# A change to a kernel

A Trainium2 kernel in raw Bass. Each change is traced through the code before it is run; then its result is given, and at the end why.

## The inputs

From the reference program:

~~~python
kernel_name = 'mk_dlrm_tower_d1_rec_r8_f7c4b3'
~~~

The reference program's inputs, by name, type and shape:

~~~text
r_dense_t: float32 [2048, 256]
ids: int32 [2048, 26]
tbl_0: float32 [12500, 64]
tbl_1: float32 [1250, 64]
tbl_2: float32 [125000, 64]
tbl_3: float32 [12500, 64]
tbl_4: float32 [1000, 64]
tbl_5: float32 [12500, 64]
tbl_6: float32 [1000, 64]
tbl_7: float32 [12500, 64]
tbl_8: float32 [125000, 64]
tbl_9: float32 [1000, 64]
tbl_10: float32 [1000, 64]
tbl_11: float32 [1000, 64]
tbl_12: float32 [1000, 64]
tbl_13: float32 [125000, 64]
tbl_14: float32 [12500, 64]
tbl_15: float32 [1250, 64]
tbl_16: float32 [1000, 64]
tbl_17: float32 [1250, 64]
tbl_18: float32 [1250, 64]
tbl_19: float32 [12500, 64]
tbl_20: float32 [12500, 64]
tbl_21: float32 [1000, 64]
tbl_22: float32 [12500, 64]
tbl_23: float32 [1000, 64]
tbl_24: float32 [1250, 64]
tbl_25: float32 [1250, 64]
W_top1: float32 [768, 512]
b_top1: float32 [512]
W_top2: float32 [512, 256]
b_top2: float32 [256]
W_top3: float32 [256, 1]
L0_rec_Wd: float32 [128, 256]
L0_rec_gd: float32 [128]
L0_rec_bd: float32 [128]
L0_rec_Ws: float32 [128, 64]
L0_rec_gs: float32 [128]
L0_rec_bs: float32 [128]
L0_rec_Wsi: float32 [32, 26]
L0_rec_gsi: float32 [32]
L0_rec_bsi: float32 [32]
L0_rec_Wl: float32 [512, 528]
L0_rec_gl: float32 [512]
L0_rec_bl: float32 [512]
~~~

## The kernel

This version passes the check below. Parts that the changes do not touch are left out, as marked.

~~~python
from contextlib import ExitStack
import numpy as np
import concourse.bass as bass
from concourse import mybir
F32 = mybir.dt.float32
I32 = mybir.dt.int32
ALU = mybir.AluOpType
ACT = mybir.ActivationFunctionType
AX = mybir.AxisListType
P = 128
B = 2048
NS = 26
D = 64
E = 128
PR = 32
MAXD = 512
KEEP = 384
DD = 256
H1, H2 = 512, 256
EPS = 1e-5
UNIT = 128
NU = B // UNIT
BLK = 64
TILES = BLK * NS // P
COLS = 2 * D
SUP = 256
NSUP = B // SUP
GRP = 16
ZC = PR + 2
C0 = 2
CZ = C0 + ZC
LOW = PR // 2
SLOTS = 7
ROW_LO = 3
ROW_HI = 5
SPLIT = LOW * ROW_LO
# ... lines 37 to 39 left out
DB = 4
GROUPS = ((0, 4), (4, 7), (7, 10), (10, 13))
PIECES = ((0, 3), (3, 5), (5, 7))
def first_sample(t):
    return P * t // NS
def mix_pieces(h):
    out = []
    for t in range(GRP * NS * h // P, (GRP * NS * (h + 1) - 1) // P + 1):
        lo = max(GRP * h, first_sample(t))
# ... lines 49 to 61 stand in the diff
def unit(s, lag):
    c = s - lag
    return c // 4 if c >= 0 and c % 4 == 0 and c // 4 < NU else None
# ... lines 65 to 87 stand in the diff
            return ctx.enter_context(nc.sbuf_tensor(name, shape, dt))
        def ps(name):
            return ctx.enter_context(nc.psum_tensor(name, [P, 512], F32))
        def sem(name):
            return ctx.enter_context(nc.semaphore(name))
        ids = sb("ids", [P, NU * 2 * TILES], I32)
# ... lines 94 to 102 left out
        mixrows = sb("mixrows", [P, TILES, PR])
        mixmask = sb("mixmask", [P, TILES, 6])
        mix_w = sb("mix_w", [P, TILES, 6, PR])
        cvec = sb("cvec", [P, PR])
        biasc = sb("biasc", [P, PR])
# ... lines 108 to 112 left out
        b1c, b2c, w3c = vecs[:, 12:16], vecs[:, 16:18], vecs[:, 18:20]
        gq = sb("gq", [P, SLOTS])
        half = sb("half", [P, SLOTS])
        bq = sb("bq", [P, QS])
        wdt = sb("wdt", [P, 2, E])
        wz = sb("wz", [P, SLOTS, MAXD])
        w1 = sb("w1", [P, KT1, H1])
        w2 = sb("w2", [P, 4, H2])
        sel = sb("sel", [P, 4, P])
# ... lines 122 to 124 left out
        wsib = prod[:, :, :].rearrange("p t c -> p (t c)")[:, 0:PR * NS].rearrange("p (v n) -> p v n", n=NS)
# ... lines 126 to 132 left out
        zbig = sb("zbig", [P, 2, CZ, 32])
        wfull = sb("wfull", [P, QS, MAXD])
        zs = sb("zs", [P, 4, SLOTS, 32])
        zr = sb("zr", [P, SLOTS, P])
        zt = sb("zt", [P, 3, SUP])
        h1 = sb("h1", [P, 4, SUP])
        h2 = sb("h2", [P, 2, SUP])
        wx = h1[:, 0:2, :].rearrange("p c b -> p (c b)")
        zn = sb("zn", [P, KEEP])
        part = sb("part", [P, MAXD])
# ... lines 143 to 146 left out
        dense = sb("dense", [P, DB, 2, SUP])
# ... lines 148 to 154 left out
        yrow = sb("yrow", [1, SUP])
        bank_t, bank_g, bank_u = ps("bank_t"), ps("bank_g"), ps("bank_u")
        bank_y = [ps("bank_y0"), ps("bank_y1")]
        bank_z = ps("bank_z")
        bank_h, bank_m = ps("bank_h"), ps("bank_m")
        last_banks = (bank_t, bank_u, bank_y[0], bank_y[1])
# ... lines 161 to 163 left out
        dense_in = [sem(f"dense_in{c}") for c in range(DB)]
        pre_v, pre_p, pre_a = sem("pre_v"), sem("pre_p"), sem("pre_a")
        late_v, late_p, part_ok, ones_ok = sem("late_v"), sem("late_p"), sem("part_ok"), sem("ones_ok")
        turned, embt_ok, grammed, prod_ok = sem("turned"), sem("embt_ok"), sem("grammed"), sem("prod_ok")
        var_ok, vclip_ok, std_ok, rstd_ok, scaled = (
            sem("var_ok"), sem("vclip_ok"), sem("std_ok"), sem("rstd_ok"), sem("scaled"))
        mixed, u_ok, projected = sem("mixed"), sem("u_ok"), sem("projected")
        y_ok, sq_ok, ssum_ok, sstd_ok, srs_ok, t_ok = (
            sem("y_ok"), sem("sq_ok"), sem("ssum_ok"), sem("sstd_ok"), sem("srs_ok"), sem("t_ok"))
        xcol_ok, z_done, zc_ok, sumcol_ok = sem("xcol_ok"), sem("z_done"), sem("zc_ok"), sem("sumcol_ok")
        zs_in, zr_ok = [sem("zs_in0"), sem("zs_in1")], sem("zr_ok")
        flat_done, hst_ok, hmv_ok, hstd_ok, hrs_ok, zn_ok = (
            sem("flat_done"), sem("hst_ok"), sem("hmv_ok"), sem("hstd_ok"), sem("hrs_ok"), sem("zn_ok"))
        znt_done, zt_ok = sem("znt_done"), sem("zt_ok")
        top1_done, h1_ok = sem("top1_done"), sem("h1_ok")
        last_done = sem("last_done")
        top2_done, h2_ok, top3_done, y_out = sem("top2_done"), sem("h2_ok"), sem("top3_done"), sem("y_out")
        x_done, xst_ok, xmv_ok, xstd_ok, xrs_ok, xn_ok, xt_done, xs_ok, sx_done, sx_ok = (
            sem("x_done"), sem("xst_ok"), sem("xmv_ok"), sem("xstd_ok"), sem("xrs_ok"), sem("xn_ok"),
            sem("xt_done"), sem("xs_ok"), sem("sx_done"), sem("sx_ok"))
        stored = sem("stored")
        N_SMALL = 9
        N_LATE = 7
        def after(eng, s, value):
            if value > 0:
                eng.wait_ge(s, value)
        block = ctx.enter_context(nc.Block())
        @block.gpsimd
        def _(pool):
            pool.wait_ge(ids_ok, 1)
            for u in range(NU):
# ... lines 195 to 200 stand in the diff
                            pool.indirect_dma_start(
                                emb[:, e, t, D * a:D * a + D], None, x_in["tables"],
                                bass.IndirectOffsetOnAxis(ap=ids[:, col:col + 1], axis=0),
                            ).then_inc(emb_in[e][c], 16)
        @block.sync
        def _(sp):
            def load_dense(i):
                after(sp, top1_done, 2 * (i - DB) + 2)
                sp.dma_start(dense[:, i % DB, :, :], x_in["dense"][:, :, SUP * i:SUP * i + SUP]
                             ).then_inc(dense_in[i % DB], 16)
            sp.dma_start(ids[:, :], x_in["ids"]).then_inc(ld_ids, 16)
            sp.dma_start(row0[:, :], x_in["row0"]).then_inc(ld_ids, 16)
            sp.dma_start(wt2[0:D, :], x_in["wst"]).then_inc(ld_small, 16)
            sp.dma_start(wt2[D:P, :], x_in["wst"]).then_inc(ld_small, 16)
            sp.dma_start(eye[:, :], x_in["eye"]).then_inc(ld_small, 16)
            sp.dma_start(gsb[:, :], x_in["gs"].partition_broadcast(P)).then_inc(ld_small, 16)
            sp.dma_start(vecs[:, :], x_in["vecs"]).then_inc(ld_small, 16)
            sp.dma_start(wdt[:, :, :], x_in["wdt"]).then_inc(ld_small, 16)
            sp.dma_start(mixrows[:, :, :], x_in["mixrows"]).then_inc(ld_small, 16)
            sp.dma_start(mixmask[:, :, :], x_in["mixmask"]).then_inc(ld_small, 16)
            sp.dma_start(wsib, x_in["wsi"].partition_broadcast(P)).then_inc(ld_small, 16)
            load_dense(0)
            sp.dma_start(wfull[:, :, :], x_in["wfull"]).then_inc(ld_late, 16)
            sp.dma_start(bq[:, :], x_in["bq"]).then_inc(ld_late, 16)
            sp.dma_start(wz[:, :, :], x_in["wrows"]).then_inc(ld_late, 16)
            sp.dma_start(gq[:, :], x_in["gq"]).then_inc(ld_late, 16)
            sp.dma_start(half[:, :], x_in["half"]).then_inc(ld_late, 16)
            sp.dma_start(wx, x_in["wx"]).then_inc(ld_late, 16)
            sp.dma_start(sel[:, :, :], x_in["sel"]).then_inc(ld_late, 16)
            for i in range(1, DB):
                load_dense(i)
            sp.dma_start(w1[:, :, :], x_in["w1"]).then_inc(ld_mlp, 16)
            sp.dma_start(w2[:, :, :], x_in["w2"]).then_inc(ld_mlp, 16)
            def move_products(u):
                b = u % 2
# ... lines 236 to 242 stand in the diff
                    sp.dma_start(zs[SPLIT:P, j], zbig[high:end, b, 1:1 + ROW_HI * SLOTS, :]
                                 ).then_inc(zs_in[b], 16)
            for s in range(STEPS):
# ... lines 246 to 252 stand in the diff
        @block.tensor
        def _(pe):
            pe.wait_ge(pre_v, 3)
            pe.transpose(bank_t[:, 0:P], wt2[:, :], eye[:, :]).then_inc(pre_p, 1)
            pe.wait_ge(pre_a, 1)
            pe.matmul(bank_u[:, 0:D], wc2[:, :], wc2[:, 0:D], start=True, stop=True).then_inc(pre_p, 1)
            pe.wait_ge(pre_a, 3)
            def turn(u, k):
                e, (t0, t1) = u % EB, GROUPS[k]
                pe.wait_ge(emb_in[e][k], 16 * 2 * (t1 - t0) * (u // EB + 1))
                after(pe, embt_ok, 4 * u + k)
                for t in range(t0, t1):
                    mm = pe.transpose(bank_t[:, P * (t - t0):P * (t - t0) + P], emb[:, e, t, :], eye[:, :])
                mm.then_inc(turned, 1)
# ... lines 267 to 274 stand in the diff
                                   start=True, stop=True)
                mm.then_inc(grammed, 1)
            def mix(u, h):
                e = u % EB
                pieces = mix_pieces(h)
                if u == 0 and h == 0:
                    pe.wait_ge(pre_v, 9)
                pe.wait_ge(scaled, 4 * u + h + 1)
                after(pe, u_ok, 4 * u + h)
                for c, (t, lo, cnt) in enumerate(pieces):
                    o = PR * (lo - GRP * h)
                    w0 = PR * (lo - first_sample(t))
                    mm = pe.matmul(
                        bank_u[:, o:o + PR * cnt], emb[:, e, t, :],
                        mix_w[:, t, :, :].rearrange("p s v -> p (s v)")[:, w0:w0 + PR * cnt],
                        start=(c == 0), stop=(c == len(pieces) - 1), skip_group_check=True)
                mm.then_inc(mixed, 1)
            def project(u, h):
                pe.wait_ge(u_ok, 4 * u + h + 1)
                after(pe, y_ok, 2 * (4 * u + h))
                for a in range(2):
                    q = slice(D * a, D * a + D)
                    mm = pe.matmul(bank_y[a][:, :], proj[q, :], us[q, h % 2, :], start=True, stop=True)
                mm.then_inc(projected, 1)
            def products(u, h):
                pe.wait_ge(t_ok, 4 * u + h + 1)
                pe.wait_ge(xcol_ok, u + 1)
                after(pe, zc_ok, 4 * u + h)
                for g in range(2 * GRP // 4):
                    for j in range(4):
                        one = tt[:, u % 2, 2 * GRP * h + 4 * g + j, :]
                        mm = pe.matmul(bank_z[PR * j:PR * j + PR, ZC * g:ZC * g + ZC], one[:, C0:ZC], one,
                                       start=True, stop=True)
                mm.then_inc(z_done, 1)
            def flat(u, piece):
                s0, s1 = PIECES[piece]
                if piece == 0:
# ... lines 312 to 318 stand in the diff
                if s1 == SLOTS:
                    mm.then_inc(flat_done, 1)
            def turn_z(u):
                pe.wait_ge(zn_ok, u + 1)
                for c in range(3):
                    mm = pe.transpose(bank_h[:, P * c:P * c + P], zn[:, P * c:P * c + P], eye[:, :])
                mm.then_inc(znt_done, 1)
            def top1(j, piece):
                if piece == 0:
                    pe.wait_ge(zt_ok, 2 * j + 2)
                    pe.wait_ge(sx_ok, min(j + 3, NSUP))
                    after(pe, y_out, j)
                    if j == 0:
                        pe.wait_ge(ld_mlp, 32)
                if piece == 2:
                    pe.wait_ge(h1_ok, 2 * j + 1)
                for c in ((0,), (1,), (2, 3))[piece]:
                    for t in (3, 4, 0, 1, 2):
                        rhs = zt[:, t, :] if t < 3 else dense[:, j % DB, t - 3, :]
                        mm = pe.matmul(bank_m[:, SUP * (c % 2):SUP * (c % 2) + SUP],
                                       w1[:, t, P * c:P * c + P], rhs, start=(t == 3), stop=(t == 2))
                if piece > 0:
# ... lines 341 to 359 stand in the diff
                after(pe, y_out, j)
                for c in range(2):
                    for t in range(4):
                        mm = pe.matmul(bank_m[:, SUP * c:SUP * c + SUP], w2[:, t, P * c:P * c + P],
                                       h1[:, t, :], start=(t == 0), stop=(t == 3))
                mm.then_inc(top2_done, 1)
            def top3(j):
                pe.wait_ge(h2_ok, j + 1)
                for c in range(2):
                    mm = pe.matmul(bank_m[0:1, 0:SUP], w3c[:, c:c + 1], h2[:, c, :],
                                   start=(c == 0), stop=(c == 1))
                mm.then_inc(top3_done, 1)
            def dense_x(i):
# ... lines 373 to 380 stand in the diff
                                       wdt[:, c, :], start=(c == 0), stop=(c == 1))
                mm.then_inc(x_done, 1)
            def turn_x(i):
                pe.wait_ge(xn_ok, 2 * i + 2)
                for a in range(2):
                    mm = pe.transpose(bank_m[:, P * a:P * a + P], xb[:, a, :], eye[:, :])
                mm.then_inc(xt_done, 1)
            def sum_x(i):
                pe.wait_ge(xs_ok, i + 1)
# ... lines 390 to 439 stand in the diff
                if u is not None:
                    turn_z(u)
# ... lines 442 to 450 stand in the diff
            A = nc.scalar.activation
            act.wait_ge(pre_p, 1)
            act.copy(wc2[:, :], bank_t[:, 0:P]).then_inc(pre_a, 1)
            act.wait_ge(pre_p, 2)
            act.wait_ge(ones_ok, 1)
            act.mul(gram_w[0:D, 0:D], bank_u[0:D, 0:D], 1.0 / E).then_inc(pre_a, 1)
            act.mul(gram_w[D:P, D:P], bank_u[D:P, 0:D], 1.0 / E).then_inc(pre_a, 1)
            def rows_out(u, k):
                act.wait_ge(turned, 4 * u + k + 1)
                after(act, grammed, 4 * u + k - 1)
                w = P * (GROUPS[k][1] - GROUPS[k][0])
                act.copy(embt[:, k % 2, 0:w], bank_t[:, 0:w]).then_inc(embt_ok, 1)
            def root_e(u, k):
                act.wait_ge(vclip_ok, 4 * u + k + 1)
                c = slice(2 * GROUPS[k][0], 2 * GROUPS[k][1])
                A(std[:, c], var[:, c], ACT.Sqrt).then_inc(std_ok, 1)
            def mixed_out(u, h):
                act.wait_ge(mixed, 4 * u + h + 1)
                after(act, projected, 4 * u + h - 1)
                act.copy(us[:, h % 2, :], bank_u[:, :]).then_inc(u_ok, 1)
            def squares(u, h):
                act.wait_ge(y_ok, 2 * (4 * u + h) + 2)
                after(act, ssum_ok, 4 * u + h)
                A(sq[:, :, :], tt[:, u % 2, 2 * GRP * h:2 * GRP * h + 2 * GRP, C0:ZC], ACT.Square
                  ).then_inc(sq_ok, 1)
            def root_s(u, h):
                act.wait_ge(ssum_ok, 4 * u + h + 1)
                A(sstd[:, h % 2, :], ssum[:, h % 2, :], ACT.Sqrt, bias=epsc[:, 0:1], scale=1.0 / PR
                  ).then_inc(sstd_ok, 1)
            def products_out(u, h):
                act.wait_ge(z_done, 4 * u + h + 1)
                if h == 0:
                    after(act, zs_in[u % 2], 8 * 16 * (u // 2))
                act.copy(zbig[:, u % 2, C0:CZ, 8 * h:8 * h + 8],
                         bank_z[:, 0:8 * ZC].rearrange("p (g c) -> p c g", c=ZC)).then_inc(zc_ok, 1)
            def z_rows(u):
                act.wait_ge(zs_in[u % 2], 8 * 16 * (u // 2 + 1))
                after(act, flat_done, u)
                act.copy(zr[:, :, :].rearrange("p s (j g) -> p s j g", j=4),
                         zs[:, :, :, :].rearrange("p j s g -> p s j g")).then_inc(zr_ok, 1)
            def xcol(u):
                act.wait_ge(xs_ok, u // 2 + 1)
                after(act, z_done, 4 * (u - 1))
                act.copy(tt[:, u % 2, :, 0], xs[:, UNIT * (u % 2):UNIT * (u % 2) + UNIT]).then_inc(xcol_ok, 1)
            def place_sum_x(u):
                act.wait_ge(sx_ok, u // 2 + 1)
                after(act, zs_in[u % 2], 8 * 16 * (u // 2))
                for j in range(4):
                    rows = slice(PR * j, PR * j + PR)
                    ins = act.copy(zbig[rows, u % 2, 0, :], xsum[rows, u % 2, j, :])
                ins.then_inc(sumcol_ok, 1)
            def root_x(i):
                act.wait_ge(xmv_ok, i + 1)
                A(xstd[:, :], xmv[:, :, 1], ACT.Sqrt, bias=epsc[:, 0:1]).then_inc(xstd_ok, 1)
            def gains_x(i):
                act.wait_ge(xt_done, i + 1)
                after(act, sx_done, i)
                after(act, xcol_ok, 2 * i)
                A(xs[:, :].rearrange("p (a g j) -> p a j g", a=2, j=4),
                  bank_m[:, 0:SUP].rearrange("p (a j g) -> p a j g", a=2, j=4),
                  ACT.Identity, scale=gdcol, bias=bdcol).then_inc(xs_ok, 1)
            def sum_x_out(i):
                act.wait_ge(sx_done, i + 1)
                after(act, sumcol_ok, 2 * i)
                act.copy(xsum[:, :, :, :], bank_m[:, SUP:2 * SUP].rearrange("p (a g j) -> p a j g", a=2, j=4)
                         ).then_inc(sx_ok, 1)
            def root_h(u):
                act.wait_ge(hmv_ok, u + 1)
                A(hstd[:, :], hmv[:, 1:2], ACT.Sqrt, bias=epsc[:, 0:1]).then_inc(hstd_ok, 1)
            def gains_z(u):
                act.wait_ge(znt_done, u + 1)
                if u % 2 == 0:
                    after(act, top1_done, u)
                for c in range(3):
                    ins = A(zt[:, c, P * (u % 2):P * (u % 2) + P], bank_h[:, P * c:P * c + P], ACT.Identity,
                            scale=glc[:, c:c + 1], bias=blc[:, c:c + 1])
                ins.then_inc(zt_ok, 1)
            def relu1(j, pair):
                act.wait_ge(top1_done, 2 * j + pair + 1)
                if pair == 0:
                    after(act, top2_done, j)
                for c in (2 * pair, 2 * pair + 1):
# ... lines 533 to 544 stand in the diff
                for c in range(2):
                    ins = A(h2[:, c, :], bank_m[:, SUP * c:SUP * c + SUP], ACT.Relu,
                            bias=b2c[:, c:c + 1])
                ins.then_inc(h2_ok, 1)
            def store_y(j):
                act.wait_ge(top3_done, j + 1)
                after(act, stored, 16 * j)
                act.copy(yrow[:, :], bank_m[0:1, 0:SUP]).then_inc(y_out, 1)
                act.wait_ge(y_out, j + 1)
                act.dma_start(out[:, SUP * j:SUP * j + SUP], yrow[:, :]).then_inc(stored, 16)
            for s in range(STEPS):
# ... lines 556 to 566 stand in the diff
                    relu1(j, 0)
# ... lines 568 to 599 stand in the diff
                c = chunk(s, CHAIN_AT)
                if c:
                    root_s(*c)
# ... lines 603 to 609 stand in the diff
        @block.vector
        def _(dve):
            TT = dve.tensor_tensor
            dve.memset(epsc[:, :], EPS)
            dve.memset(ones[:, :], 1.0)
            dve.memset(gram_w[:, :], 0.0)
            dve.memset(zbig[:, :, 1, :], 1.0)
# ... lines 617 to 619 left out
            TT(drawn, drawn,
               row0[:, :].unsqueeze(1).broadcast_to([P, NU, 2 * TILES]), ALU.add).then_inc(ids_ok, 1)
            dve.wait_ge(ld_small, 16 * N_SMALL)
            dve.wait_ge(ones_ok, 1)
            dve.tensor_reduce(small[:, 0:1], wt2[:, :], AX.X, ALU.add).then_inc(pre_v, 1)
# ... lines 625 to 629 left out
            TT(proj[:, :], wt2[:, :], gsb[:, :], ALU.mult)
            dve.tensor_reduce(small[:, 2:2 + TILES], mixrows[:, :, :], AX.X, ALU.add).then_inc(pre_v, 1)
            dve.tensor_reduce(cvec[:, :], wsib, AX.X, ALU.add).then_inc(pre_v, 1)
            dve.wait_ge(pre_v, 5)
            dve.scalar_tensor_tensor(out=mixrows[:, :, :],
                                     in0=small[:, 2:2 + TILES].unsqueeze(2).broadcast_to([P, TILES, PR]),
                                     scalar=-1.0 / PR, in1=mixrows[:, :, :], op0=ALU.mult, op1=ALU.add
                                     ).then_inc(pre_v, 1)
            dve.tensor_reduce(small[:, 16:17], cvec[:, :], AX.X, ALU.add).then_inc(pre_v, 1)
            dve.wait_ge(pre_v, 7)
            dve.scalar_tensor_tensor(out=biasc[:, :], in0=small[:, 16:17].broadcast_to([P, PR]),
                                     scalar=-1.0 / PR, in1=cvec[:, :], op0=ALU.mult, op1=ALU.add
                                     ).then_inc(pre_v, 1)
            for s in range(6):
                ins = TT(mix_w[:, :, s, :], mixrows[:, :, :],
                         mixmask[:, :, s:s + 1].broadcast_to([P, TILES, PR]), ALU.mult)
            ins.then_inc(pre_v, 1)
# ... lines 647 to 653 stand in the diff
                    for q in range(1, QS):
                        dve.wait_ge(part_ok, q)
                        dve.scalar_tensor_tensor(out=part[:, :], in0=wfull[:, q, :], scalar=bq[:, q:q + 1],
                                                 in1=part[:, :], op0=ALU.mult, op1=ALU.add).then_inc(part_ok, 1)
                    dve.wait_ge(part_ok, QS)
                    dve.tensor_scalar(small[:, 18:19], bpcol, E / 2.0, None, ALU.mult)
                    dve.tensor_scalar(sel[:, 0:2, :], sel[:, 0:2, :], gpcol, None, ALU.mult)
# ... lines 661 to 681 stand in the diff
                TT(prod[:, t0:t1, :].rearrange("p t c -> p (t c)"), bank_g[:, 0:COLS * (t1 - t0)],
                   emb[:, u % EB, t0:t1, :].rearrange("p t c -> p (t c)"), ALU.mult).then_inc(prod_ok, 1)
            def reduce_e(u, k):
                t0, t1 = GROUPS[k]
                c = slice(2 * t0, 2 * t1)
                dve.wait_ge(prod_ok, 4 * u + k + 1)
                dve.tensor_reduce(var[:, c], prod[:, t0:t1, :].rearrange("p t (a d) -> p (t a) d", a=2), AX.X,
                                  ALU.add).then_inc(var_ok, 1)
                dve.wait_ge(var_ok, 4 * u + k + 1)
                dve.tensor_scalar(var[:, c], var[:, c], 0.0, EPS, ALU.max, ALU.add).then_inc(vclip_ok, 1)
# ... lines 692 to 698 stand in the diff
                TT(rows, rows, rstd.unsqueeze(2).broadcast_to([P, 2 * (t1 - t0), D]), ALU.mult
                   ).then_inc(scaled, 1)
            def add_bias(u, h):
                dve.wait_ge(projected, 4 * u + h + 1)
                if h == 0:
                    after(dve, z_done, 4 * (u - 1))
                if u == 0 and h == 0:
                    dve.wait_ge(pre_v, 10)
                for a in range(2):
                    q0 = GRP * (2 * h + a)
                    TT(tt[:, u % 2, q0:q0 + GRP, C0:ZC],
                       bank_y[a][:, :].rearrange("p (q v) -> p q v", v=PR),
                       biasc[:, :].unsqueeze(1).broadcast_to([P, GRP, PR]), ALU.add).then_inc(y_ok, 1)
            def sum_s(u, h):
                dve.wait_ge(sq_ok, 4 * u + h + 1)
# ... lines 714 to 721 stand in the diff
                TT(y, y, srs.unsqueeze(2).broadcast_to([P, 2 * GRP, PR]), ALU.mult).then_inc(t_ok, 1)
            def stats_x(i):
                dve.wait_ge(x_done, i + 1)
                for a in range(2):
                    ins = dve.bn_stats(xst[:, a, :], bank_m[:, E * a:E * a + E])
                ins.then_inc(xst_ok, 1)
                dve.wait_ge(xst_ok, i + 1)
                for a in range(2):
                    ins = dve.bn_aggr(xmv[:, a, :], xst[:, a, :])
                ins.then_inc(xmv_ok, 1)
            def norm_x(i):
# ... lines 733 to 735 left out
                after(dve, xt_done, i)
                for a in range(2):
                    dve.tensor_scalar(xb[:, a, :], bank_m[:, E * a:E * a + E], xmv[:, a, 0:1], xrs[:, a:a + 1],
                                      ALU.subtract, ALU.mult).then_inc(xn_ok, 1)
            def stats_h(u):
                dve.wait_ge(flat_done, u + 1)
                dve.bn_stats(hst[:, :], bank_h[:, :]).then_inc(hst_ok, 1)
                dve.wait_ge(hst_ok, u + 1)
                dve.bn_aggr(hmv[:, :], hst[:, :]).then_inc(hmv_ok, 1)
            def norm_h(u):
                dve.wait_ge(hstd_ok, u + 1)
                dve.reciprocal(hrs[:, :], hstd[:, :]).then_inc(hrs_ok, 1)
                dve.wait_ge(hrs_ok, u + 1)
                after(dve, znt_done, u)
                dve.tensor_scalar(zn[:, :], bank_h[:, 0:KEEP], hmv[:, 0:1], hrs[:, :],
                                  ALU.subtract, ALU.mult).then_inc(zn_ok, 1)
            for s in range(STEPS):
# ... lines 753 to 759 stand in the diff
                if c:
                    add_bias(*c)
                if u is not None:
                    norm_h(u)
                if i is not None:
                    norm_x(i)
                c = chunk(s, SCALE_AT)
# ... lines 767 to 769 left out
                c = chunk(s, CHAIN_AT)
                if c:
                    sum_s(*c)
                c = chunk(s, SCALE_AT)
                if c:
                    scale_e(*c)
                c = chunk(s, CHAIN_AT)
# ... lines 777 to 779 left out
def order():
    g, j = np.divmod(np.arange(UNIT), 4)
    return (UNIT * np.arange(NU)[:, None] + 32 * j + g).reshape(-1)
def kernel(**inputs):
# ... lines 784 to 788 left out
    by_unit = g["ids"][at].reshape(NU, 4, 2, GRP, NS).transpose(0, 2, 1, 3, 4)
    row = np.arange(BLK * NS).reshape(TILES, P).T
    starts = np.concatenate([[0], np.cumsum([t.shape[0] for t in tables])[:-1]]).astype(np.int32)
    first = np.array([first_sample(t) for t in range(TILES)])
    p, q = np.meshgrid(np.arange(PR), np.arange(PR), indexing="ij")
# ... lines 794 to 796 left out
    wfull = wl[pair].reshape(PR, 4, QS, MAXD).transpose(1, 0, 2, 3).reshape(P, QS, MAXD)
    part, slot = np.meshgrid(np.arange(P), np.arange(SLOTS), indexing="ij")
    low = part < SPLIT
    vec = np.where(low, part // ROW_LO, LOW + (part - SPLIT) // ROW_HI)
    col = np.where(low, SLOTS * (part % ROW_LO), 1 + SLOTS * ((part - SPLIT) % ROW_HI)) + slot
    mixed = (col >= 4) & ~(low & (col >= 4 + LOW))
# ... lines 803 to 808 left out
    wx = np.zeros((P, MAXD), np.float32)
    wx[0:PR] = wl[of_x]
    sel = np.zeros((P, 4, P), np.float32)
# ... lines 812 to 815 left out
        sel[v, 3, 0] = 1.0
    dense_t = g["r_dense_t"].T
    w1 = g["W_top1"]
    w1 = np.concatenate([w1[0:KEEP], w1[MAXD:MAXD + DD]], axis=0)
    def tiles_of(w):
        return w.reshape(w.shape[0] // P, P, w.shape[1]).transpose(1, 0, 2)
    def cols(v, n):
# ... lines 823 to 826 left out
        return np.repeat(v.reshape(4, QS), PR, axis=0)
# ... lines 828 to 851 left out
        "w1": tiles_of(w1),
        "w2": tiles_of(g["W_top2"]),
        "dense": tiles_of(dense_t),
# ... lines 855 to 866 left out
~~~

## The check

Each version is built for the chip and then run in the instruction-level simulator with its race detector on. The run must end, and the outputs must be finite and agree with the reference within bounds. A version can fail by a data race, a semaphore race, a deadlock, NaN or inf, wrong values, a read of memory that it has not written, or a refusal by the build. The simulator fills memory that was never written with NaN and refuses most reads of bytes that still belong to an earlier tile.

## Change 1, to the kernel above

~~~diff
--- before.py
+++ after.py
@@ -49,13 +49,12 @@
         hi = min(GRP * (h + 1) - 1, (P * t + P - 1) // NS)
         out.append((t, lo, hi - lo + 1))
     return out
-TURN_AT, GRAM_AT, SCALE_AT, MIX_AT, PROJ_AT, CHAIN_AT, PROD_AT, ZOUT_AT = 2, 3, 4, 4, 5, 6, 7, 8
-XCOL_AT, MOVE_AT, FLAT_AT, TURNZ_AT, GAINZ_AT = 6, 11, 13, 16, 17
-DENSEX_AT, TURNX_AT, SUMX_AT = 1, 2, 3
-TOP1_AT, TOP2_AT, TOP3_AT = (22, 23, 24), 28, 29
+TURN_AT, GRAM_AT, SCALE_AT, MIX_AT, PROJ_AT, CHAIN_AT, PROD_AT, ZOUT_AT = 1, 2, 2, 2, 3, 3, 4, 4
+XCOL_AT, SUMCOL_AT, MOVE_AT, FLAT_AT, TURNZ_AT, GAINZ_AT = 2, 3, 7, 9, 12, 13
+TOP1_AT, TOP2_AT, TOP3_AT = (18, 19, 20), 24, 25
 LAST = NSUP - 1
-OPEN_AT, CLOSE_AT = 8 * LAST + 17, 8 * LAST + 21
-STEPS = CLOSE_AT + 4
+TAIL = 8 * LAST + 8
+STEPS = TAIL + 14
 def chunk(s, lag):
     c = s - lag
     return (c // 4, c % 4) if 0 <= c < 4 * NU else None
@@ -65,23 +64,37 @@
 def sup(s, lag):
     c = s - lag
     return c // 8 if c >= 0 and c % 8 == 0 and c // 8 < NSUP else None
-def top1_of(s, piece):
-    j = sup(s, TOP1_AT[piece])
-    return j if j is not None and j < LAST else None
+def x_of(s, part):
+    if s == part:
+        return 0
+    i = sup(s, part - 3)
+    return i if i else None
+def top1_of(s, part):
+    if s == TAIL + (1, 1, 2)[part]:
+        return LAST - 1
+    j = sup(s, TOP1_AT[part])
+    return j if j is not None and j < LAST - 1 else None
 def top2_of(s):
-    if s == CLOSE_AT + 1:
-        return LAST
-    if s == OPEN_AT:
+    if s == TAIL + 3:
         return LAST - 1
     j = sup(s, TOP2_AT)
     return j if j is not None and j < LAST - 1 else None
 def top3_of(s):
-    if s == CLOSE_AT + 2:
-        return LAST
-    if s == OPEN_AT + 2:
+    if s == TAIL + 4:
         return LAST - 1
     j = sup(s, TOP3_AT)
     return j if j is not None and j < LAST - 1 else None
+def gains_z_of(s):
+    if s == TAIL + 4:
+        return NU - 2
+    u = unit(s, GAINZ_AT)
+    return u if u is not None and u != NU - 2 else None
+def last_of(s, part):
+    if s == TAIL + 5 + part:
+        return 0
+    if s == TAIL + 9 + part:
+        return 1
+    return None
 def dlrm(nc, x_in, out):
     with ExitStack() as ctx:
         def sb(name, shape, dt=F32):
@@ -195,6 +208,7 @@
                 e = u % EB
                 for c, (t0, t1) in enumerate(GROUPS):
                     after(pool, mixed, 4 * (u - EB) + min(c + 2, 4))
+                    after(pool, mixed, 4 * u + c - 2)
                     for t in range(t0, t1):
                         for a in range(2):
                             col = 2 * TILES * u + 2 * t + a
@@ -236,7 +250,7 @@
                 sp.wait_ge(zc_ok, 4 * (u + 1))
                 sp.wait_ge(sumcol_ok, u + 1)
                 after(sp, zr_ok, u)
-                for j in range(4):
+                for j in range(4 if u < NU - 1 else 2):
                     low, high, end = PR * j, PR * j + LOW, PR * j + PR
                     sp.dma_start(zs[0:SPLIT, j], zbig[low:high, b, 0:ROW_LO * SLOTS, :]
                                  ).then_inc(zs_in[b], 16)
@@ -246,10 +260,10 @@
                 u = unit(s, MOVE_AT)
                 if u is not None:
                     move_products(u)
-                i = top2_of(s)
+                i = sup(s, TOP2_AT)
                 if i is not None and i + DB < NSUP:
                     load_dense(i + DB)
-            sp.wait_ge(stored, 16 * NSUP)
+            sp.wait_ge(stored, 16 * (NSUP + 1))
         @block.tensor
         def _(pe):
             pe.wait_ge(pre_v, 3)
@@ -267,8 +281,7 @@
             def gram(u, k):
                 t0, t1 = GROUPS[k]
                 pe.wait_ge(embt_ok, 4 * u + k + 1)
-                after(pe, t_ok, 4 * u + k + GRAM_AT - CHAIN_AT + 1)
-                after(pe, scaled, 4 * u + k + GRAM_AT - SCALE_AT + 1)
+                after(pe, scaled, 4 * u + k)
                 for t in range(t0, t1):
                     o = P * (t - t0)
                     mm = pe.matmul(bank_g[:, o:o + P], embt[:, k % 2, o:o + P], gram_w[:, :],
@@ -312,7 +325,7 @@
                     pe.wait_ge(zr_ok, u + 1)
                     after(pe, zt_ok, u)
                     if u == 0:
-                        pe.wait_ge(late_v, 5)
+                        pe.wait_ge(late_v, 7)
                 for s in range(s0, s1):
                     mm = pe.matmul(bank_h[:, :], zr[:, s, :], wz[:, s, :],
                                    start=(s == 0), stop=(s == SLOTS - 1))
@@ -341,19 +354,43 @@
                     mm.then_inc(top1_done, 1)
             def open_last():
                 pe.wait_ge(y_ok, 8 * NU)
-                pe.wait_ge(u_ok, 4 * NU)
-                pe.wait_ge(embt_ok, 4 * NU)
                 for c in range(4):
                     for t in (3, 4):
-                        pe.matmul(last_banks[c][:, 0:SUP], w1[:, t, P * c:P * c + P],
-                                  dense[:, LAST % DB, t - 3, :], start=(t == 3), stop=False)
-            def close_last():
-                pe.wait_ge(zt_ok, NU)
+                        pe.matmul(last_banks[c][:, 0:UNIT], w1[:, t, P * c:P * c + P],
+                                  dense[:, LAST % DB, t - 3, UNIT:2 * UNIT], start=(t == 3), stop=False)
+            def last1(a):
+                cols = slice(UNIT * a, UNIT * a + UNIT)
+                pe.wait_ge(zt_ok, NU - 1 + a)
+                if a == 0:
+                    pe.wait_ge(y_out, LAST)
                 for c in range(4):
-                    for t in range(3):
-                        mm = pe.matmul(last_banks[c][:, 0:SUP], w1[:, t, P * c:P * c + P], zt[:, t, :],
-                                       start=False, stop=(t == 2))
-                    mm.then_inc(last_done, 1)
+                    if a == 0:
+                        o, first = bank_m[:, UNIT * c:UNIT * c + UNIT], (3, 4)
+                    else:
+                        o, first = last_banks[c][:, 0:UNIT], ()
+                    for t in first + (0, 1, 2):
+                        rhs = zt[:, t, cols] if t < 3 else dense[:, LAST % DB, t - 3, cols]
+                        mm = pe.matmul(o, w1[:, t, P * c:P * c + P], rhs, start=(t == 3), stop=(t == 2))
+                    if a == 1:
+                        mm.then_inc(last_done, 1)
+                if a == 0:
+                    mm.then_inc(top1_done, 1)
+            def last2(a):
+                cols = slice(UNIT * a, UNIT * a + UNIT)
+                pe.wait_ge(h1_ok, 2 * LAST + 1 + a)
+                after(pe, y_out, LAST + a)
+                for c in range(2):
+                    for t in range(4):
+                        mm = pe.matmul(bank_m[:, UNIT * c:UNIT * c + UNIT], w2[:, t, P * c:P * c + P],
+                                       h1[:, t, cols], start=(t == 0), stop=(t == 3))
+                mm.then_inc(top2_done, 1)
+            def last3(a):
+                cols = slice(UNIT * a, UNIT * a + UNIT)
+                pe.wait_ge(h2_ok, LAST + 1 + a)
+                for c in range(2):
+                    mm = pe.matmul(bank_m[0:1, 0:UNIT], w3c[:, c:c + 1], h2[:, c, cols],
+                                   start=(c == 0), stop=(c == 1))
+                mm.then_inc(top3_done, 1)
             def top2(j):
                 pe.wait_ge(h1_ok, 2 * j + 2)
                 pe.wait_ge(sx_ok, min(j + 4, NSUP))
@@ -373,8 +410,6 @@
                 pe.wait_ge(dense_in[i % DB], 16 * (i // DB + 1))
                 after(pe, sx_ok, i)
                 after(pe, h1_ok, 2 * (i - 2))
-                if i == 1:
-                    pe.wait_ge(late_v, 5)
                 for a in range(2):
                     for c in range(2):
                         mm = pe.matmul(bank_m[:, E * a:E * a + E], dense[:, i % DB, c, P * a:P * a + P],
@@ -390,50 +425,59 @@
                 pe.matmul(bank_m[:, SUP:2 * SUP], ones[:, :], xs[:, :], start=True, stop=True
                           ).then_inc(sx_done, 1)
             def late(s):
+                if s == 4:
+                    pe.wait_ge(late_v, 2)
+                    pe.matmul(bank_h[:, :], sel[:, 0, :], part[:, :], start=True, stop=True).then_inc(late_p, 1)
+                if s == 5:
+                    pe.wait_ge(late_v, 4)
+                    pe.matmul(bank_h[:, :], sel[:, 1, :], part[:, :], start=True, stop=True).then_inc(late_p, 1)
                 if s == 6:
-                    pe.wait_ge(late_v, 2)
-                    pe.wait_ge(sx_ok, 1)
-                    pe.matmul(bank_h[:, :], sel[:, 0, :], part[:, :], start=True, stop=True)
-                    pe.matmul(bank_m[:, :], sel[:, 1, :], part[:, :], start=True, stop=True).then_inc(late_p, 1)
+                    pe.wait_ge(late_v, 5)
+                    pe.matmul(bank_h[:, :], sel[:, 2, :], part[:, :], start=True, stop=True).then_inc(late_p, 1)
                 if s == 7:
-                    pe.wait_ge(late_v, 4)
-                    pe.matmul(bank_h[:, :], sel[:, 2, :], part[:, :], start=True, stop=True)
-                    pe.matmul(bank_m[:, :], sel[:, 3, :], wx, start=True, stop=True).then_inc(late_p, 1)
+                    pe.wait_ge(late_v, 6)
+                    pe.matmul(bank_h[:, :], sel[:, 3, :], wx, start=True, stop=True).then_inc(late_p, 1)
             for s in range(STEPS):
+                c = chunk(s, PROJ_AT)
+                if c:
+                    project(*c)
+                c = chunk(s, GRAM_AT)
+                if c:
+                    gram(*c)
                 c = chunk(s, PROD_AT)
                 if c:
                     products(*c)
-                c = chunk(s, PROJ_AT)
-                if c:
-                    project(*c)
-                c = chunk(s, TURN_AT)
-                if c:
-                    turn(*c)
-                if s == OPEN_AT:
-                    top2(LAST - 1)
+                a = last_of(s, 0)
+                if a is not None:
+                    last1(a)
+                if s == TAIL + 5:
                     open_last()
                 for piece in range(3):
+                    j = top1_of(s, piece)
+                    if j is not None:
+                        top1(j, piece)
                     u = unit(s, FLAT_AT + piece)
                     if u is not None:
                         flat(u, piece)
-                    j = top1_of(s, piece)
-                    if j is not None:
-                        top1(j, piece)
-                if s == CLOSE_AT:
-                    close_last()
                 j = top3_of(s)
                 if j is not None:
                     top3(j)
                 j = top2_of(s)
-                if j is not None and s != OPEN_AT:
+                if j is not None:
                     top2(j)
-                i = sup(s, DENSEX_AT)
+                a = last_of(s, 1)
+                if a is not None:
+                    last2(a)
+                a = last_of(s, 2)
+                if a is not None:
+                    last3(a)
+                i = x_of(s, 0)
                 if i is not None:
                     dense_x(i)
-                i = sup(s, TURNX_AT)
+                i = x_of(s, 1)
                 if i is not None:
                     turn_x(i)
-                i = sup(s, SUMX_AT)
+                i = x_of(s, 2)
                 if i is not None:
                     sum_x(i)
                 u = unit(s, TURNZ_AT)
@@ -442,9 +486,9 @@
                 c = chunk(s, MIX_AT)
                 if c:
                     mix(*c)
-                c = chunk(s, GRAM_AT)
-                if c:
-                    gram(*c)
+                c = chunk(s, TURN_AT)
+                if c:
+                    turn(*c)
                 late(s)
         @block.scalar
         def _(act):
@@ -533,12 +577,43 @@
                     ins = A(h1[:, c, :], bank_m[:, SUP * (c % 2):SUP * (c % 2) + SUP],
                             ACT.Relu, bias=b1c[:, c:c + 1])
                 ins.then_inc(h1_ok, 1)
-            def relu_last():
-                act.wait_ge(top2_done, LAST)
+            def last_relu1(a):
+                cols = slice(UNIT * a, UNIT * a + UNIT)
+                if a == 0:
+                    act.wait_ge(top1_done, 2 * LAST + 1)
+                    act.wait_ge(top2_done, LAST)
                 for c in range(4):
-                    act.wait_ge(last_done, c + 1)
-                    ins = A(h1[:, c, :], last_banks[c][:, 0:SUP], ACT.Relu, bias=b1c[:, c:c + 1])
-                ins.then_inc(h1_ok, 2)
+                    if a == 1:
+                        act.wait_ge(last_done, c + 1)
+                    o = last_banks[c][:, 0:UNIT] if a else bank_m[:, UNIT * c:UNIT * c + UNIT]
+                    ins = A(h1[:, c, cols], o, ACT.Relu, bias=b1c[:, c:c + 1])
+                ins.then_inc(h1_ok, 1)
+            def last_relu2(a):
+                cols = slice(UNIT * a, UNIT * a + UNIT)
+                act.wait_ge(top2_done, LAST + 1 + a)
+                act.wait_ge(top3_done, LAST)
+                for c in range(2):
+                    ins = A(h2[:, c, cols], bank_m[:, UNIT * c:UNIT * c + UNIT], ACT.Relu, bias=b2c[:, c:c + 1])
+                ins.then_inc(h2_ok, 1)
+            def last_store(a):
+                cols = slice(UNIT * a, UNIT * a + UNIT)
+                act.wait_ge(top3_done, LAST + 1 + a)
+                act.wait_ge(stored, 16 * LAST)
+                act.copy(yrow[:, cols], bank_m[0:1, 0:UNIT]).then_inc(y_out, 1)
+                act.wait_ge(y_out, LAST + 1 + a)
+                act.dma_start(out[:, SUP * LAST + UNIT * a:SUP * LAST + UNIT * a + UNIT], yrow[:, cols]
+                              ).then_inc(stored, 16)
+            def move_rest():
+                b = (NU - 1) % 2
+                act.wait_ge(zc_ok, 4 * NU)
+                act.wait_ge(sumcol_ok, NU)
+                act.wait_ge(zr_ok, NU - 1)
+                for j in range(2, 4):
+                    low, high, end = PR * j, PR * j + LOW, PR * j + PR
+                    act.dma_start(zs[0:SPLIT, j], zbig[low:high, b, 0:ROW_LO * SLOTS, :]
+                                  ).then_inc(zs_in[b], 16)
+                    act.dma_start(zs[SPLIT:P, j], zbig[high:end, b, 1:1 + ROW_HI * SLOTS, :]
+                                  ).then_inc(zs_in[b], 16)
             def relu2(j):
                 act.wait_ge(top2_done, j + 1)
                 after(act, top3_done, j)
@@ -556,11 +631,11 @@
                 c = chunk(s, PROJ_AT)
                 if c:
                     mixed_out(*c)
-                c = chunk(s, ZOUT_AT)
-                if c:
-                    products_out(*c)
-                u = unit(s, GAINZ_AT)
-                if u is not None:
+                c = chunk(s, GRAM_AT)
+                if c:
+                    rows_out(*c)
+                u = gains_z_of(s)
+                if u is not None and u != NU - 2:
                     gains_z(u)
                 j = top1_of(s, 2)
                 if j is not None:
@@ -568,42 +643,55 @@
                 j = top1_of(s - 1, 2)
                 if j is not None:
                     relu1(j, 1)
-                if s == CLOSE_AT + 1:
-                    relu_last()
                 j = top2_of(s - 1)
                 if j is not None:
                     relu2(j)
                 j = top3_of(s - 1)
                 if j is not None:
                     store_y(j)
-                i = sup(s - 1, TURNX_AT)
+                a = last_of(s, 1)
+                if a is not None:
+                    last_relu1(a)
+                a = last_of(s, 2)
+                if a is not None:
+                    last_relu2(a)
+                a = last_of(s, 3)
+                if a is not None:
+                    last_store(a)
+                i = x_of(s - 1, 1)
                 if i is not None:
                     gains_x(i)
-                i = sup(s - 1, SUMX_AT)
+                i = x_of(s - 1, 2)
                 if i is not None:
                     sum_x_out(i)
-                c = chunk(s, GRAM_AT)
-                if c:
-                    rows_out(*c)
+                c = chunk(s, CHAIN_AT)
+                if c:
+                    squares(*c)
+                c = chunk(s, ZOUT_AT)
+                if c:
+                    products_out(*c)
+                    if c == (NU - 1, 3):
+                        move_rest()
+                c = chunk(s, SCALE_AT)
+                if c:
+                    root_e(*c)
                 u = unit(s, TURNZ_AT)
                 if u is not None:
                     root_h(u)
-                i = sup(s, TURNX_AT)
+                i = x_of(s, 1)
                 if i is not None:
                     root_x(i)
-                c = chunk(s, CHAIN_AT)
-                if c:
-                    squares(*c)
-                c = chunk(s, SCALE_AT)
-                if c:
-                    root_e(*c)
                 c = chunk(s, CHAIN_AT)
                 if c:
                     root_s(*c)
                 u = unit(s, XCOL_AT)
                 if u is not None:
                     xcol(u)
+                u = unit(s, SUMCOL_AT)
+                if u is not None:
                     place_sum_x(u)
+                if gains_z_of(s) == NU - 2:
+                    gains_z(NU - 2)
                 u = unit(s - 1, MOVE_AT)
                 if u is not None:
                     z_rows(u)
@@ -647,7 +735,7 @@
             dve.wait_ge(pre_v, 9)
             dve.tensor_scalar(biasc[:, :], biasc[:, :], bscol, None, ALU.mult).then_inc(pre_v, 1)
             def late(s):
-                if s == 4:
+                if s == 3:
                     dve.wait_ge(ld_late, 16 * N_LATE)
                     TT(gq[:, :], gq[:, :], half[:, :], ALU.mult).then_inc(late_v, 1)
                     dve.tensor_scalar(part[:, :], wfull[:, 0, :], bq[:, 0:1], None, ALU.mult).then_inc(part_ok, 1)
@@ -661,21 +749,17 @@
                     dve.tensor_scalar(sel[:, 3, :], sel[:, 3, :], bpcol, None, ALU.mult)
                     dve.wait_ge(late_v, 1)
                     dve.tensor_scalar(gq[:, :], gq[:, :], growcol, None, ALU.mult).then_inc(late_v, 1)
-                if s == 5:
+                if s == 4:
                     dve.wait_ge(late_v, 2)
                     dve.tensor_scalar(sel[:, 2, :], sel[:, 2, :], small[:, 18:19], None, ALU.mult)
                     for q in range(SLOTS):
                         ins = dve.tensor_scalar(wz[:, q, :], wz[:, q, :], gq[:, q:q + 1], None, ALU.mult)
                     ins.then_inc(late_v, 1)
-                if s == 6:
-                    dve.wait_ge(late_v, 3)
-                    dve.wait_ge(late_p, 1)
-                    TT(wz[:, 2, :], wz[:, 2, :], bank_h[:, :], ALU.add)
-                    TT(wz[:, 3, :], wz[:, 3, :], bank_m[:, :], ALU.add).then_inc(late_v, 1)
-                if s == 7:
-                    dve.wait_ge(late_p, 2)
-                    TT(wz[:, 1, :], wz[:, 1, :], bank_h[:, :], ALU.add)
-                    TT(wz[:, 0, :], wz[:, 0, :], bank_m[:, :], ALU.add).then_inc(late_v, 1)
+                if s in (5, 6, 7, 8):
+                    q = (2, 3, 1, 0)[s - 5]
+                    dve.wait_ge(late_v, s - 2)
+                    dve.wait_ge(late_p, s - 4)
+                    TT(wz[:, q, :], wz[:, q, :], bank_h[:, :], ALU.add).then_inc(late_v, 1)
             def times_e(u, k):
                 t0, t1 = GROUPS[k]
                 dve.wait_ge(grammed, 4 * u + k + 1)
@@ -692,7 +776,7 @@
             def scale_e(u, k):
                 t0, t1 = GROUPS[k]
                 dve.wait_ge(std_ok, 4 * u + k + 1)
-                rstd = bank_g[:, 2 * GRP:2 * GRP + 2 * (t1 - t0)]
+                rstd = bank_g[:, 0:2 * (t1 - t0)]
                 dve.reciprocal(rstd, std[:, 2 * t0:2 * t1]).then_inc(rstd_ok, 1)
                 dve.wait_ge(rstd_ok, 4 * u + k + 1)
                 rows = emb[:, u % EB, t0:t1, :].rearrange("p t (a d) -> p (t a) d", a=2)
@@ -714,8 +798,8 @@
                 dve.tensor_reduce(ssum[:, h % 2, :], sq[:, :, :], AX.X, ALU.add).then_inc(ssum_ok, 1)
             def scale_t(u, h):
                 dve.wait_ge(sstd_ok, 4 * u + h + 1)
-                after(dve, prod_ok, min(4 * u + h + CHAIN_AT - SCALE_AT + 1, 4 * NU))
-                srs = bank_g[:, 0:2 * GRP]
+                after(dve, zc_ok, 4 * u + h)
+                srs = bank_z[:, 512 - 2 * GRP:512]
                 dve.reciprocal(srs, sstd[:, h % 2, :]).then_inc(srs_ok, 1)
                 dve.wait_ge(srs_ok, 4 * u + h + 1)
                 y = tt[:, u % 2, 2 * GRP * h:2 * GRP * h + 2 * GRP, C0:ZC]
@@ -753,7 +837,7 @@
                 u = unit(s, TURNZ_AT)
                 if u is not None:
                     stats_h(u)
-                i = sup(s, TURNX_AT)
+                i = x_of(s, 1)
                 if i is not None:
                     stats_x(i)
                 c = chunk(s, CHAIN_AT)
~~~

### Trace

Step 1. The hunks in order.
- Schedule constants: every lag is changed, SUMCOL_AT is new, TAIL replaces OPEN_AT and CLOSE_AT.
- Helpers: x_of, top1_of, top2_of, top3_of, gains_z_of and last_of decide which step runs which call.
- Pool: an added wait on `mixed`, paces the gathers into emb.
- SP: the last unit moves two of four j; load_dense is keyed on sup; the final `stored` count is NSUP + 1.
- PE gram: waits on `embt_ok` and `scaled` only; bank_g.
- PE flat: late_v 7 instead of 5.
- PE tail: open_last, last1, last2, last3; bank_m, last_banks, top1_done, last_done.
- PE dense_x drops a late_v wait; late uses only bank_h; the PE loop is reordered.
- ACT: last_relu1, last_relu2, last_store, move_rest; zs, h1, h2, yrow, stored.
- ACT loop: rows_out goes up; squares, products_out and root_e go ahead of root_h and root_x.
- DVE late: steps 3 to 8, with `bank_h` added to one wz slot per step in steps 5 to 8.
- DVE scale_e: rstd in bank_g from column 0. scale_t: srs in bank_z, columns 480 to 511.
- DVE loop: stats_x keyed on x_of.

Step 2. Pool: `after(pool, mixed, 4 * u + c - 2)`. Can a gather wait on a mix that needs that gather? For c = 3 it waits for mix(u,0). mix_pieces(0) covers t = 0 to 415 // 128 = 3, all in group 0, and that mix needs `scaled` 4u+1 only. turn(u,3) is at step 4u+4, mix(u,0) at 4u+2. For c = 2 it waits on mix(u-1,3) at step 4u+1, before turn(u,2) at 4u+3. No cycle arises.

Step 3. bank_g: gram(k) waits `scaled` 4u+k, so scale_e(k-1), the last DVE user of the bank, is done. scale_e's reciprocal overwrites columns that times_e has read, but it waits on std_ok, which follows prod_ok through var_ok and vclip_ok. Ordered.

Step 4. bank_z: products writes columns 0 to 8·34-1 = 271, and srs takes 480 to 511 of the same bank. Can DVE touch the bank while PE or ACT does? scale_t waits `zc_ok` 4u+h, so products_out of the previous chunk is over; products(h) waits t_ok 4u+h+1, which the final multiply raises. The three engines take turns.

Step 5. late: DVE step 3 brings late_v to 2, step 4 to 3. PE step 4 writes bank_h (late_p 1). DVE step 5 waits late_v 3 and late_p 1, gives 4; PE step 5 waits 4. The pairs go on to late_p 4 and late_v 7 at DVE step 8. flat(0) at step 9 waits 7. The sel to wz mapping (0→2, 1→3, 2→1, 3→0) is as before. wx sits in h1, first overwritten by relu1(0,0) at step 20, after PE's step 7 read. This closes.

Step 6. move_rest: ACT runs it at step 67 after products_out(15,3). Its waits are zc_ok 64, sumcol_ok 16 (place_sum_x(15) at step 63) and zr_ok 15 (z_rows(14) at step 64). All precede it on ACT's own queue. zs_in[1] still gets 8·16 for unit 15 and z_rows(15) at step 68 waits for the full 1024.

Step 7. x schedule: x_of(s, 1) gives i = 0 at s = 1, then s = 8i - 2, so i = 1 at s = 6. gains_x(1) is at s = 7, xcol(2) at s = 10, sum_x_out(1) at s = 8 after place_sum_x(1) at s = 7. These counts agree.

Step 8. The ACT reordering against DVE's order. ACT's new text, in one step, is
`c = chunk(s, SCALE_AT)` … `root_e(*c)`, then `root_h(u)`, then `root_x(i)`.
root_e opens with `act.wait_ge(vclip_ok, 4 * u + k + 1)`. Does DVE raise that before it needs root_h or root_x?
DVE's loop reads: stats_h, stats_x, `add_bias(*c)`, `norm_h(u)`, `norm_x(i)`, then `c = chunk(s, SCALE_AT)` with lines 767 to 769 left out, then sum_s, then scale_e, then lines 777 to 779 left out. vclip_ok comes only from reduce_e. The loop up to norm_x is printed whole: the last hunk shows all seven lines from 753 and the listing continues with add_bias. So reduce_e's call can only stand after norm_x. It cannot usefully stand after scale_e either, since scale_e waits on std_ok, and that makes no difference to what follows.

Step 9. By hand at step 12: unit(12, TURNZ_AT = 12) = 0 and chunk(12, SCALE_AT = 2) = index 10, which is (2, 2).
- DVE: stats_h(0) raises hmv_ok; add_bias(2,1) runs; norm_h(0) executes `dve.wait_ge(hstd_ok, u + 1)`, value 1. hstd_ok is raised by root_h(0) alone.
- ACT: squares(2,1) needs add_bias, already done; products_out(2,0) needs z_done; root_e(2,2) waits vclip_ok 11. root_h(0) stands behind it.
- vclip_ok 11 needs reduce_e(2,2), called behind norm_h(0) on DVE.
Could count 11 have been reached earlier? reduce_e raises vclip_ok once per chunk and is called under chunk(s, SCALE_AT), one chunk a step; after step 11 the count is 10. So neither engine moves. The Trainium skill's PSUM page states that ScalarE and VectorE queues are strict FIFO, so root_h cannot overtake root_e.

Step 10. The same shape arises earlier. At step 6, x_of(6, 1) = 1 and the SCALE chunk is index 4, (1, 0). ACT holds root_e(1,0) on vclip_ok 5 before root_x(1). norm_x(1) comes before reduce_e(1,0) on DVE. Its opening lines 733 to 735 are left out, but xrs must come from xstd, which root_x writes. The stop is therefore likely at step 6 and, from printed waits, unavoidable at step 12. Step 1 is safe: chunk(1, 2) is None.
Before the change, root_h and root_x stood ahead of root_e on ACT, in keeping with DVE's order.

Step 11. The remaining tail, briefly. last1(0) waits zt_ok 15 and y_out 7; last_relu1(0) waits top1_done 15, two per earlier super plus last1(0)'s one. h1_ok 15 and 16 match last2. last_store sends two halves, so `stored` reaches 16·9, as SP waits. None of this is reached.

Step 12. Weighing. The bank reuses, gather pacing, late chain and tail counts close. The moved root_e makes a two-engine cycle on every schedule: ACT waits vclip_ok from DVE, DVE waits xstd_ok or hstd_ok from ACT. It does not depend on timing and comes before any output is written. The forecast is a hang at step 6, or at the latest step 12.

Verdict before the run: it deadlocks (chance of passing: 4 in 100).

### Result

The version deadlocked.

~~~text
DeadlockException: Deadlock detected!
simulate(): machine quiescent with 14 timeline(s) still parked — deadlock:
  Core 0: ACT waits for DVE, DVE waits for ACT.
  Core 0: ACT is stuck at I-5894 (Activation, kernel.py:510): vclip_ok (Sem133) is 4 and must be >= 5. DVE I-7471 (TensorScalarPtr, kernel.py:775) would add 1, but comes 6 instructions after I-7461, where DVE is stuck; 59 more instructions would add to it.
  Core 0: DVE is stuck at I-7461 (Reciprocal, kernel.py:818): xstd_ok (Sem171) is 1 and must be >= 2. ACT I-5896 (Activation, kernel.py:548) would add 1, but comes 1 instruction after I-5894, where ACT is stuck; 6 more instructions would add to it.
  Core 0: SP is stuck at I-1441 (EventSemaphore, just before k
~~~

## Trying a fix

Step 10 found the reported stop: ACT holds root_e(1,0) at vclip_ok 4 of 5 while DVE holds norm_x(1) at xstd_ok 1 of 2. Place root_e behind root_x. A second crossed order is printed: top1(6,0) at step 65 waits y_out 6, yet top3(5) follows it on PE, so it needs step 66.

~~~diff
--- before.py
+++ after.py
@@ -71,5 +71,5 @@
     return i if i else None
 def top1_of(s, part):
-    if s == TAIL + (1, 1, 2)[part]:
+    if s == TAIL + (2, 2, 3)[part]:
         return LAST - 1
     j = sup(s, TOP1_AT[part])
@@ -673,7 +673,4 @@
                     if c == (NU - 1, 3):
                         move_rest()
-                c = chunk(s, SCALE_AT)
-                if c:
-                    root_e(*c)
                 u = unit(s, TURNZ_AT)
                 if u is not None:
@@ -682,4 +679,7 @@
                 if i is not None:
                     root_x(i)
+                c = chunk(s, SCALE_AT)
+                if c:
+                    root_e(*c)
                 c = chunk(s, CHAIN_AT)
                 if c:
~~~

root_h and root_x now release DVE's norms before ACT waits for vclip_ok. At step 66 top3(5) is already issued, and store_y(5) comes before relu1(6,0), now at 67. top2(6) at 67 follows top1(6,2) and waits for relu1(6,1) at ACT step 68, which needs nothing behind top2(6). last1(0) at 69 still finds y_out 7. The risk is a fault in left-out lines or a race that the hang hid. Chance of passing: 85 in 100.

The patched version passed the check.

The patched version passed, so both reorderings together are sound in the simulator; it was not run on a chip. The patch cures the `root_e` cycle. The move of `top1(6, ·)` follows from the printed calls, but no run tested it alone. It gives up `root_e` ahead of `root_h` and `root_x`, and one step of `top1(6, ·)`'s early start. By the printed calls, placing `root_h` and `root_x` ahead of `squares`, as before the change, would also mend the first order.

## Why change 1 failed

The deciding rule is per-engine program order: a call may wait only for work that the other engines can reach without a later call of the waiting engine. The Trainium skill's PSUM page calls the ScalarE and VectorE queues strict FIFO, so a chip would hang too (not run). Before the change, `root_h` and `root_x` stood ahead of `root_e`, in DVE's order.

The same rule governs a second fault in the code, which the first stop hid and no run showed alone. `top1(6, 0)` at step 65 waits on `after(pe, y_out, j)` for store_y(5), and that needs top3(5), which stands behind it on PE. Moving top3(5) ahead within step 65 would not be enough. store_y(5) runs at ACT step 66 behind mixed_out(15,3), which needs the mix that PE issues after `top1` in step 65. Before the change the plain lags protected this: top3(5) fell at step 69 and top1(6,0) at step 70.

The trace in hindsight. Steps 8 to 10 decided it: ACT's order set against DVE's, then run by hand.

Step 10 held the stop at step 6 to be likely only, because the opening lines of norm_x are left out. The message settles that doubt, so the run ends at step 6. The step 12 cycle through hstd_ok was never reached in the failing run. The place of the reduce_e call was inferred from left-out lines; the message's 6 instructions agree.

Step 11 counted the tail and Step 12 said that its counts close. The counts do add up, but the order of calls on PE at step 65 was not walked, and there `top1(6, 0)` stands ahead of top3(5). The patched version moves both faults' lines and passes, so it does not show separately what the second move does.

To carry over. When calls are reordered within a step on one in-order engine, list each call's wait and its raiser's place on its own engine, with what stands ahead of the raiser there, and run a step where an occasional call (here root_x) coincides with a per-step one (root_e). Do the same at steps with special constants, such as TAIL + 1: matching counts do not prove the order.
